# A change to a kernel

A Trainium2 kernel in raw Bass. Each change is traced through the code before it is run; then its result is given, and at the end why.

## The inputs

The reference program's inputs, by name, type and shape:

~~~text
L0_attn_x: float32 [4, 1024, 256]
L0_attn_Wq: float32 [256, 256]
L0_attn_bq: float32 [256]
L0_attn_Wk: float32 [256, 256]
L0_attn_bk: float32 [256]
L0_attn_Wv: float32 [256, 256]
L0_attn_bv: float32 [256]
L0_attn_W1: float32 [256, 256]
L0_attn_b1: float32 [256]
L0_attn_W2: float32 [1024, 256]
L0_attn_b2: float32 [1024]
L0_attn_W3: float32 [256, 1024]
L0_attn_b3: float32 [256]
L0_ffn_Wq: float32 [256, 256]
L0_ffn_Wk: float32 [256, 256]
L0_ffn_Wv: float32 [256, 256]
L0_ffn_Wo: float32 [256, 256]
L0_ffn_g1: float32 [256]
L0_ffn_b1: float32 [256]
L0_ffn_g2: float32 [256]
L0_ffn_b2: float32 [256]
L0_ffn_Wg: float32 [256, 8]
L0_ffn_W1: float32 [8, 256, 128]
L0_ffn_W2: float32 [8, 128, 256]
~~~

## The kernel

This version passes the check below. Parts that the changes do not touch are left out, as marked.

~~~python
from contextlib import ExitStack
import concourse.bass as bass
from concourse import mybir
ACT = mybir.ActivationFunctionType
ALU = mybir.AluOpType
AX = mybir.AxisListType
F32 = mybir.dt.float32
F32R = mybir.dt.float32r
BF16 = mybir.dt.bfloat16
U32 = mybir.dt.uint32
P = 128
B, S, D = 4, 1024, 256
HID = 1024
NH, DK = 16, 16
NE, EH = 8, 128
T = S // P
K = D // P
HALF = 512
C = S // HALF
TH = T // C
M2 = HID // P
# ... lines 22 to 29 stand in the diff
class Signal:
    def __init__(self, ctx, nc, name, per, credit=0):
        self.sem, self.per, self.credit = nc.alloc_semaphore(name), per, credit
    def at(self, b, n, more=0):
        n += self.credit
        assert n > 0
        return b * self.per + more + n
# ... lines 37 to 78 left out
    def tile_stats(self, dve, b, t, src):
        dve.bn_stats(self.stats[:, t, :], src).then_inc(self.stats_done.sem, 1)
    def half_moments(self, dve, b, c):
        dve.wait_ge(self.stats_done.sem, self.stats_done.at(b, TH * c + TH))
        dve.sem_inc(self.stats_seen, 1)
        for t in range(TH * c, TH * c + TH):
            dve.bn_aggr(self.mean_var[:, t, :], self.stats[:, t, :]).then_inc(self.moments_done.sem, 1)
        dve.wait_ge(self.moments_done.sem, self.moments_done.at(b, TH * c + TH))
        dve.tensor_scalar(self.var_eps[:, TH * c:TH * c + TH], self.mean_var[:, TH * c:TH * c + TH, 1],
                          LN_EPS, None, ALU.add).then_inc(self.eps_added.sem, 1)
    def half_rstd(self, pool, b, c):
        pool.wait_ge(self.eps_added.sem, self.eps_added.at(b, c + 1))
        half = slice(TH * c, TH * c + TH)
        pool.tensor_tensor(self.rstd[:, half], self.var_eps[:, half], self.mhalf[:, 0:TH],
                           ALU.pow).then_inc(self.rstd_ready.sem, 1)
    def wait_rstd(self, eng, b, c):
        eng.wait_ge(self.rstd_ready.sem, self.rstd_ready.at(b, c + 1))
    def normalise(self, dve, t, dst, src):
        return dve.tensor_scalar(dst, src, self.mean_var[:, t, 0:1], self.rstd[:, t:t + 1],
                                 ALU.subtract, ALU.mult)
def three_products(pe, out, w, m, first, last):
    pe.matmul(out, w[0], m[0], start=first, stop=False)
    pe.matmul(out, w[0], m[1], start=False, stop=False)
    return pe.matmul(out, w[1], m[0], start=False, stop=last)
def cosine_block(nc, outer, ident, mhalf, x, x1, weights, b_qk, b_v, b_1, b_2, b_3):
    wqk, wv, w1, w2, w3 = weights
    with ExitStack() as ctx:
        def sb(name, shape, dt=F32):
            return ctx.enter_context(nc.sbuf_tensor(name, shape, dt))
        def signal(name, per, credit=0):
            return Signal(ctx, nc, name, per, credit)
# ... lines 110 to 114 left out
        x_res = qk[:, 0:T // 2, :].rearrange("p t (u d) -> p (t u) d", u=2)
        xn = qk[:, T // 2:T, :].rearrange("p t (u d) -> p (t u) d", u=2)
        xT = pair("xT", [P, K, S])
# ... lines 118 to 121 left out
        oT = pair("oT", [P, K, HALF])
# ... lines 123 to 135 left out
        banks = ctx.enter_context(nc.psum_tensor("banks", [P, 8, HALF], F32))
        X, Y = 0, 4
# ... lines 138 to 154 left out
        v_ready = signal("v_ready", T // 2)
# ... lines 156 to 167 left out
        den_inverted = signal("den_inverted", T)
        o_done = signal("o_done", T)
        oT_ready = signal("oT_ready", 2 * K)
        oT_hi = signal("oT_hi", 2 * K)
        oT_lo = signal("oT_lo", 2 * K)
# ... lines 173 to 187 left out
        x1b = x1.rearrange("b (t p) d -> b p t d", p=P)
# ... lines 189 to 200 left out
            def batch(b, last):
                if not last:
                    sp.wait_ge(x_normed.sem, x_normed.at(b, T))
                    load_x(b + 1)
                sp.wait_ge(qkT_ready.sem, qkT_ready.at(b, 4 * K))
                sp.dma_start(x_res, xb[b]).then_inc(xres_loaded.sem, 16)
                for c in range(C):
                    sp.wait_ge(x1_done.sem, x1_done.at(b, TH * c + TH))
                    sp.dma_start(x1b[b, :, TH * c:TH * c + TH, :], tok[:, TH * c:TH * c + TH, :])\
                        .then_inc(x1_stored[c].sem, 16)
# ... lines 211 to 220 left out
            def batch(b, last):
                for c in range(C):
                    pool.wait_ge(floored.sem, floored.at(b, c + 1))
                    half = slice(TH * c, TH * c + TH)
                    pool.tensor_tensor(rnorm[:, half, :], ssq_floor[:, half, :],
                                       mhalf[:, 0:2 * TH].rearrange("p (t u) -> p t u", u=2),
                                       ALU.pow).then_inc(rnorm_ready.sem, 1)
                if not last:
                    for c in range(C):
                        ln_in.half_rstd(pool, b + 1, c)
                for c in range(C):
                    ln_out.half_rstd(pool, b, c)
# ... lines 233 to 345 left out
            def input_rows(b):
                for c in range(C):
                    dve.wait_ge(x_loaded[c].sem, x_loaded[c].at(b, 16))
                    for t in range(TH * c, TH * c + TH):
                        ln_in.tile_stats(dve, b, t, x_in[:, t, :])
                    ln_in.half_moments(dve, b, c)
                for c in range(C):
                    ln_in.wait_rstd(dve, b, c)
                    for t in range(TH * c, TH * c + TH):
                        ln_in.normalise(dve, t, xn[:, t, :], x_in[:, t, :]).then_inc(x_normed.sem, 1)
# ... lines 356 to 415 left out
        def _(pe):
# ... lines 417 to 492 left out
            with pe.Fori(0, B) as b:
# ... lines 494 to 521 left out
                for n in range(4 * K):
                    c, which, k = n // (2 * K), n // K % 2, n % K
# ... lines 524 to 544 left out
def expert_block(nc, ident, mhalf, x1, out, weights, wg_in, cols):
    wqk, wv, wo, w1, w2 = weights
    with ExitStack() as ctx:
        def sb(name, shape, dt=F32):
            return ctx.enter_context(nc.sbuf_tensor(name, shape, dt))
        def signal(name, per, credit=0):
            return Signal(ctx, nc, name, per, credit)
# ... lines 552 to 576 stand in the diff
        neg_lo = sb("neg_lo", [T, 2, P], BF16)
# ... lines 578 to 591 left out
        cwT = sb("cwT", [TH * NE, C, P])
# ... lines 593 to 601 stand in the diff
        ln_o = LayerNorm(ctx, nc, "ln_o", mhalf)
        STEPS, STEP_GAP = 19, 6
        NST, NM, NMT = 2 * T, T + 1, NH * (T + 1)
        consts = nc.alloc_semaphore("b_consts_loaded")
        prepared = nc.alloc_semaphore("b_buffers_prepared")
        taken = {eng: nc.alloc_semaphore(f"wait_taken_{eng}") for eng in ("sp", "pool", "dve", "pe")}
        x1_loaded = [signal(f"b_x1_loaded{c}", 16) for c in range(C)]
        z_done = signal("z_done", T)
        a_normed = signal("a_normed", T)
# ... lines 611 to 613 left out
        f_lo = signal("f_lo", 2 * K, 2)
        NQ = 2 * K * C
        qk_ready = signal("b_qk_ready", NQ)
        part1_done = signal("part1_done", NQ)
# ... lines 618 to 628 stand in the diff
        neg_hi_done = signal("neg_hi_done", NH, 2)
        neg_lo_done = signal("neg_lo_done", NH, 2)
        st_ready = signal("st_ready", NH * NST)
# ... lines 632 to 645 stand in the diff
        xfT_ready = signal("xfT_ready", 2 * K)
# ... lines 647 to 659 left out
        up_done = signal("up_done", C * NE, C * NE)
        up_hi = signal("up_hi", C * NE)
        up_lo = signal("up_lo", C * NE)
        down_ready = signal("down_ready", T)
# ... lines 664 to 670 stand in the diff
        def m_index(q):
# ... lines 672 to 675 left out
        def _(sp):
# ... lines 677 to 692 stand in the diff
                        sp.wait_ge(st_ready.sem, st_ready.at(b, NST * (j + 1), i * HPI * NST))
                        sp.sem_inc(taken["sp"], 1)
# ... lines 695 to 736 stand in the diff
                        sp.wait_ge(cw_spread.sem, cw_spread.at(b, c))
# ... lines 738 to 750 stand in the diff
        def _(pool):
            for sig in (neg_hi_done, neg_lo_done):
                pool.sem_inc(sig.sem, sig.credit)
# ... lines 754 to 766 stand in the diff
                                   neg_hi[:, slot % 2, :]).then_inc(shift_loaded[slot].sem, 16)
            def negate_max(b, i, j, ring):
                slot = j % HPI
                pool.wait_ge(max_read.sem, max_read.at(b, ring, i * HPI * NM))
# ... lines 771 to 782 left out
            def head_values(b, i, j):
                pool.wait_ge(pv_done.sem, pv_done.at(b, 4 * (j - 1), i * HPI * 4))
                pool.sem_inc(taken["pool"], 1)
                first = i * HPI * DK + j * DK
                pool.tensor_copy(vh[:, j % 2, :, 0:DK], v[:, :, bass.ds(first, DK)]).then_inc(vh_ready.sem, 1)
            def heads(b, i, last):
                for j in range(HPI):
                    if not (last and j == HPI - 1):
# ... lines 791 to 807 stand in the diff
                    pool.wait_ge(cw_row_loaded.sem, cw_row_loaded.at(b, 16 * (c + 1)))
                    if c > 0:
                        pool.wait_ge(up_done.sem, up_done.at(b, NE * c))
                    pool.sem_inc(taken["pool"], 1)
# ... lines 812 to 820 stand in the diff
                act.wait_ge(st_ready.sem, st_ready.at(b, NST * j + n + 1, i * HPI * NST))
                if n % 4 == 0:
                    act.wait_ge(pv_done.sem, pv_done.at(b, 4 * j + n // 4 - 3, i * HPI * 4))
# ... lines 824 to 837 stand in the diff
                    c, k = divmod(n, K)
                    act.wait_ge(xT_ready.sem, xT_ready.at(b, n + 1))
                    act.wait_ge(f_lo.sem, f_lo.at(b, n - 1))
                    act.activation(f32[:, n % 2, :], banks[:, X + n, :], ACT.Identity, bias=col["b1"][:, k:k + 1],
                                   scale=col["g1"][:, k:k + 1]).then_inc(f_done.sem, 1)
                    act.wait_ge(f_done.sem, f_done.at(b, n + 1))
                    act.activation(xT[0][:, k, HALF * c:HALF * c + HALF], f32[:, n % 2, :], ACT.Copy)\
                        .then_inc(f_hi.sem, 1)
# ... lines 846 to 866 stand in the diff
                        act.wait_ge(xfT_ready.sem, xfT_ready.at(b, n + 1))
                        act.activation(xf32[:, k, :], banks[:, (X, Y)[c] + k, :], ACT.Identity,
                                       bias=col["b2"][:, k:k + 1], scale=col["g2"][:, k:k + 1]).then_inc(xf_done.sem, 1)
# ... lines 870 to 878 left out
                    for n in range(NE * c, NE * c + NE):
                        act.wait_ge(up_done.sem, up_done.at(b, n + 1))
# ... lines 881 to 890 stand in the diff
                dve.wait_ge(neg_lo_done.sem, neg_lo_done.at(b, head - 1, i * HPI))
                dve.tensor_scalar(neg[:, head % 2, :], banks[0:T, 2 * (step % 2), 0:P], -1.0, None, ALU.mult)\
                    .then_inc(max_read.sem, 1)
            def tile_maximum(b, i, head, q, done):
                step = done - 1
# ... lines 896 to 924 stand in the diff
                    dve.tensor_tensor(z[:, t, :], banks[:, (X, Y)[c] + t % 4, 0:D], z[:, t, :], ALU.add)\
                        .then_inc(x2_done.sem, 1)
                    dve.wait_ge(x2_done.sem, x2_done.at(b, t + 1))
                    ln_m.tile_stats(dve, b, t, z[:, t, :])
# ... lines 929 to 938 left out
            def choose_experts(b, c):
                half, done = slice(TH * c, TH * c + TH), STEPS * c
# ... lines 941 to 995 left out
            def block_rows(b, tiles):
                for t in tiles:
                    dve.wait_ge(down_ready.sem, down_ready.at(b, t + 1))
                    dve.tensor_tensor(xn[:, t, :], banks[:, Y + t % 4, 0:D], z[:, t, :], ALU.add)\
                        .then_inc(y_done.sem, 1)
                    dve.wait_ge(y_done.sem, y_done.at(b, t + 1))
                    ln_o.tile_stats(dve, b, t, xn[:, t, :])
            def block_output(b, c):
# ... lines 1004 to 1035 stand in the diff
                    dve.wait_ge(f_hi.sem, f_hi.at(b, n + 1))
                    dve.tensor_tensor(xT[1][:, k, half], f32[:, n % 2, :], xT[0][:, k, half].bitcast(F32),
                                      ALU.subtract).then_inc(f_lo.sem, 1)
                for n in range(NQ + 1):
                    if n < NQ:
# ... lines 1041 to 1054 stand in the diff
                for q in range(T):
                    tile_maximum(b, 0, 1, q, T + 1 + q + 1)
# ... lines 1057 to 1064 stand in the diff
                expert_input_lo(b, 0)
# ... lines 1066 to 1074 left out
                ln_o.half_moments(dve, b, 0)
                expert_hidden(b, 1)
                block_output(b, 0)
# ... lines 1078 to 1092 stand in the diff
                    mm = pe.matmul(banks[:, 2 * pair_of + c, :], q_stack[0:STACK, slot, P * q:P * q + P],
                                   k_stack[0:STACK, slot, HALF * c:HALF * c + HALF], start=True, stop=True)
                mm.then_inc(max_ready.sem, 1)
            def transpose_maxima(b, i, head, done, need):
# ... lines 1097 to 1099 left out
            def transposed_scores(b, i, j, n):
                kt, c, slot = n // C, n % C, j
# ... lines 1102 to 1105 left out
                rows = STACK + SHIFT_ROWS
                pe.matmul(banks[:, ST + n % 2, :], k_stack[0:rows, slot, P * kt:P * kt + P],
                          q_stack[0:rows, slot, HALF * c:HALF * c + HALF], start=True, stop=True)\
                    .then_inc(st_ready.sem, 1)
            def weigh_values(b, i, j, g):
                pe.wait_ge(exp_done.sem, exp_done.at(b, NST * j + 4 * g + 4, i * HPI * NST))
# ... lines 1112 to 1122 stand in the diff
                    base, more = RING_0 + NM * j, not (last and j >= HPI - 2)
# ... lines 1124 to 1143 left out
            def project_attention(b, c):
# ... lines 1145 to 1154 stand in the diff
                pe.wait_ge(x2_done.sem, x2_done.at(b, TH * (c + 1)))
# ... lines 1156 to 1208 left out
            with pe.Fori(0, B) as b:
                for n in range(2 * K):
                    c, k = divmod(n, K)
                    if n == 0:
                        pe.wait_ge(up_done.sem, up_done.at(b, 0))
# ... lines 1214 to 1220 stand in the diff
                    if n == 0:
                        pe.wait_ge(y_done.sem, y_done.at(b, 0))
                    if n < C:
                        pe.wait_ge(f_lo.sem, f_lo.at(b, K * (n + 1)))
                    if n >= 4:
                        pe.wait_ge(rest_done.sem, rest_done.at(b, n - 3))
                    for k in range(K):
                        first = D * which + P * m
# ... lines 1229 to 1255 stand in the diff
                gate_rows(b, 0)
# ... lines 1257 to 1265 left out
def build(nc, a, out):
    x = a["x"]
    x1 = nc.dram_tensor("x1_rows", [B, S, D], F32).ap()
    with ExitStack() as ctx:
        ident = ctx.enter_context(nc.sbuf_tensor("ident", [P, P], F32))
        mhalf = ctx.enter_context(nc.sbuf_tensor("minus_half", [P, 2 * T], F32))
        def rows(w):
# ... lines 1273 to 1275 left out
        with nc.cleanup_on_exit(), ExitStack() as inner:
            wqk, wv, w1 = (pair(inner, n, [P, K, w]) for n, w in (("wqk", 2 * D), ("wv", D), ("w1", D)))
# ... lines 1278 to 1282 left out
        with ExitStack() as inner:
            wqk, wv, wo = (pair(inner, n, [P, K, w]) for n, w in (("uqk", 2 * D), ("uv", D), ("uo", D)))
# ... lines 1285 to 1311 left out
~~~

## The check

Each version is built for the chip and then run in the instruction-level simulator with its race detector on. The run must end, and the outputs must be finite and agree with the reference within bounds. A version can fail by a data race, a semaphore race, a deadlock, NaN or inf, wrong values, a read of memory that it has not written, or a refusal by the build. The simulator fills memory that was never written with NaN and refuses most reads of bytes that still belong to an earlier tile.

## Change 1, to the kernel above

~~~diff
--- before.py
+++ after.py
@@ -22,8 +22,10 @@
 LN_EPS = 1e-5
 NORM_FLOOR = 1e-24
 PARTS = 3
-STACK = 6 * DK
+NPOS = 6
+STACK = NPOS * DK
 SHIFT_ROWS = 2
+QUARTER = S // 4
 HPI = 4
 VW = 32
 LAST_M = 9
@@ -552,25 +554,28 @@
         def pair(name, shape):
             return sb(f"{name}_hi", shape, F32R), sb(f"{name}_lo", shape, F32R)
         z = sb("z", [P, T, D])
+        z_next = sb("z_next", [P, T, D])
         xn = sb("xn", [P, T, D])
         cut = pair("cut", [P, NE * HALF])
         xT = [m[:, 0:K * S].rearrange("p (k s) -> p k s", k=K) for m in cut]
-        oT = [m[:, K * S:2 * K * S].rearrange("p (c k s) -> p c k s", c=C, k=K) for m in cut]
+        oT = [m[:, K * S:2 * K * S].rearrange("p (k s) -> p k s", k=K) for m in cut]
         hidden = [m[:, :].rearrange("p (e s) -> p e s", e=NE) for m in cut]
         v = sb("v_rows", [P, T, D])
         vh = sb("v_head", [P, 2, T, VW])
         f32 = sb("f32_b", [P, 2, HALF])
-        parts = sb("parts", [P, 2, PARTS, HALF], BF16)
         q_stack = sb("q_stack", [P, HPI, S], BF16)
         k_stack = sb("k_stack", [P, HPI, S], BF16)
-        probs = sb("probs", [P, 4 * 4, HALF])
+        probs = sb("probs", [P, 2 * T, HALF])
+        parts = probs[:, 0:2 * K * PARTS, :].bitcast(BF16).rearrange("p (n a) s -> p n a s", a=PARTS)
         cw_all = probs[:, 0:8, :].rearrange("p n s -> p (n s)")
         cw_row = probs[:, 8:16, :].rearrange("p n s -> p (n s)")
-        o_out = sb("o_out", [P, 2, HALF])
-        o_in = sb("o_in", [P, 4, K, HALF])
-        xf32 = sb("xf32", [P, K, HALF])
+        o_out = sb("o_out", [P, 2, QUARTER])
+        inv_out = sb("inv_out", [P, 2, QUARTER])
+        o_num = sb("o_num", [P, K, S])
+        o_inv = sb("o_inv", [P, K, S])
+        xf32 = o_num[:, 0, :].rearrange("p (k s) -> p k s", k=K)
+        x_res = o_inv[:, :, :].rearrange("p k (t d) -> p (k t) d", d=D)
         xfT = pair("xfT", [P, K, HALF])
-        x_res = sb("x_res", [P, TH, D])
         maxima = sb("maxima", [P, 2, T])
         neg = sb("neg", [T, 2, P])
         neg_hi = sb("neg_hi", [T, 2, P], BF16)
@@ -593,9 +598,10 @@
         banks = ctx.enter_context(nc.psum_tensor("banks_b", [P, 8, HALF], F32))
         X, Y = 0, 4
         ST, PV = 4, 6
-        q_dram = nc.dram_tensor("q_parts", [B, D, PARTS, S], BF16).ap()
-        k_dram = nc.dram_tensor("k_parts", [B, D, PARTS, S], BF16).ap()
-        o_dram = nc.dram_tensor("o_parts", [B, NH, P, HALF], F32).ap()
+        q_dram = nc.dram_tensor("q_parts", [B, D, NPOS, S], BF16).ap()
+        k_dram = nc.dram_tensor("k_parts", [B, D, NPOS, S], BF16).ap()
+        o_dram = nc.dram_tensor("o_rows", [B, NH, VW, S], F32).ap()
+        inv_dram = nc.dram_tensor("inv_rows", [B, NH, S], F32).ap()
         ln_z = LayerNorm(ctx, nc, "ln_z", mhalf)
         ln_a = LayerNorm(ctx, nc, "ln_a", mhalf)
         ln_m = LayerNorm(ctx, nc, "ln_m", mhalf)
@@ -618,11 +624,12 @@
         rest_done = signal("rest_done", NQ)
         part2_done = signal("part2_done", NQ)
         part3_done = signal("part3_done", NQ)
-        parts_stored = [signal(f"parts_stored{n}", 16 * NQ // 2, 16) for n in range(2)]
+        parts_stored = signal("parts_stored", 16 * 3 * 2 * K)
+        z_copied = signal("z_copied", 1)
         v_ready = signal("b_v_ready", T // 2)
         v_copied = signal("v_copied", T // 2)
         vh_ready = signal("vh_ready", NH)
-        stack_loaded = [signal(f"stack_loaded{n}", 6 * 16 * NH // HPI) for n in range(HPI)]
+        stack_loaded = [signal(f"stack_loaded{n}", 2 * 16 * NH // HPI) for n in range(HPI)]
         shift_loaded = [signal(f"shift_loaded{n}", 2 * 16 * NH // HPI, 32 * (n >= HPI - 2)) for n in range(HPI)]
         max_ready = signal("max_ready", NMT)
         max_read = signal("max_read", NMT, 2)
@@ -632,14 +639,12 @@
         exp_done = signal("exp_done", NH * NST, 2)
         pv_done = signal("pv_done", 4 * NH, 8)
         o_copied = signal("o_copied", NH, 2)
-        o_stored = [signal(f"o_stored{n}", 16 * NH // 2, 16) for n in range(2)]
-        o_loaded = signal("o_loaded", C * 16 * 8)
-        num_summed = signal("num_summed", C)
-        den_summed = signal("den_summed", C)
-        den_inverted = signal("b_den_inverted", C)
-        o_divided = signal("o_divided", C)
-        oT_hi = signal("b_oT_hi", C)
-        oT_lo = signal("b_oT_lo", C)
+        inverted = signal("inverted", NH, 2)
+        o_stored = [signal(f"o_stored{n}", 32 * NH // 2, 32) for n in range(2)]
+        o_loaded = signal("o_loaded", 16 * 2 * K)
+        o_divided = [signal(f"o_divided{k}", C) for k in range(K)]
+        oT_hi = signal("b_oT_hi", K * C)
+        oT_lo = signal("b_oT_lo", K * C)
         wo_ready = signal("wo_ready", T)
         x2_done = signal("x2_done", T)
         m_normed = signal("m_normed", T)
@@ -664,7 +669,7 @@
         y_done = signal("y_done", T, T)
         y_normed = signal("y_normed", T)
         out_done = signal("out_done", T)
-        res_loaded = signal("res_loaded", 16 * C)
+        res_loaded = signal("res_loaded", 16)
         out_stored = [signal(f"out_stored{c}", 16, 16) for c in range(C)]
         x1b = x1.rearrange("b (t p) d -> b p t d", p=P)
         outb = out.rearrange("b (t p) d -> b p t d", p=P)
@@ -677,16 +682,23 @@
             for n in cols:
                 sp.dma_start(col[n][:, :], cols[n]).then_inc(consts, 16)
             sp.dma_start(wg[:, :, :], wg_in.rearrange("(k p) e -> p k e", p=P)).then_inc(consts, 16)
+            def load_x1(b):
+                for c in range(C):
+                    sp.dma_start(z_next[:, TH * c:TH * c + TH, :], x1b[b, :, TH * c:TH * c + TH, :])\
+                        .then_inc(x1_loaded[c].sem, 16)
+            def store_parts(b, m, which):
+                own = parts[:, 2 * m + which, :, :]
+                sources = ((own, own[:, 0:2, :], own[:, 0:1, :]) if which else
+                           (own[:, 0:1, :].to_broadcast([P, 3, S]), own[:, 1:2, :].to_broadcast([P, 2, S]),
+                            own[:, 2:3, :]))
+                sp.wait_ge(part3_done.sem, part3_done.at(b, (2 * m + which + 1) * C))
+                for first, many, src in zip((0, 3, 5), (3, 2, 1), sources):
+                    sp.dma_start((q_dram, k_dram)[which][b, P * m:P * m + P, first:first + many, :], src)\
+                        .then_inc(parts_stored.sem, 16)
             def load_stack(b, slot, row):
-                first = 0
-                for part, many in ((0, 3), (1, 2), (2, 1)):
-                    rows = slice(first, first + DK * many)
-                    sp.dma_start(q_stack[rows, slot, :], q_dram[b, bass.ds(row, DK), part:part + 1, :]
-                                 .rearrange("r p s -> p r s").to_broadcast([many, DK, S]))\
-                        .then_inc(stack_loaded[slot].sem, 16)
-                    sp.dma_start(k_stack[rows, slot, :], k_dram[b, bass.ds(row, DK), 0:many, :]
-                                 .rearrange("r p s -> p r s")).then_inc(stack_loaded[slot].sem, 16)
-                    first += DK * many
+                for stack, rows in ((q_stack, q_dram), (k_stack, k_dram)):
+                    sp.dma_start(stack[0:STACK, slot, :], rows[b, bass.ds(row, DK), :, :]
+                                 .rearrange("r a s -> (r a) s")).then_inc(stack_loaded[slot].sem, 16)
             def heads(b, i, last):
                 for j in range(HPI):
                     if not last:
@@ -695,42 +707,44 @@
                         load_stack(b, j, i * HPI * DK + (HPI + j) * DK)
                     sp.wait_ge(o_copied.sem, o_copied.at(b, j + 1, i * HPI))
                     sp.sem_inc(taken["sp"], 1)
-                    sp.dma_start(o_dram[b, i * HPI + j], o_out[:, j % 2, :]).then_inc(o_stored[j % 2].sem, 16)
-            with sp.Fori(0, B) as b:
-                for c in range(C):
-                    sp.wait_ge(y_done.sem, y_done.at(b, TH * (c + 1) - T))
-                    sp.dma_start(z[:, TH * c:TH * c + TH, :], x1b[b, :, TH * c:TH * c + TH, :])\
-                        .then_inc(x1_loaded[c].sem, 16)
-                for n in range(NQ):
-                    m, which, c = n // (2 * C), n // C % 2, n % C
-                    sp.wait_ge(part3_done.sem, part3_done.at(b, n + 1))
-                    sp.dma_start((q_dram, k_dram)[which][b, P * m:P * m + P, :, HALF * c:HALF * c + HALF],
-                                 parts[:, n % 2, :, :]).then_inc(parts_stored[n % 2].sem, 16)
-                    if n == 2 * C - 1:
-                        for u in range(2):
-                            sp.wait_ge(parts_stored[u].sem, parts_stored[u].at(b, 16 * (n + 1) // 2))
+                    sp.dma_start(o_dram[b, i * HPI + j].rearrange("d (u s) -> u d s", u=4), o_out[:, j % 2, :])\
+                        .then_inc(o_stored[j % 2].sem, 16)
+                    sp.wait_ge(inverted.sem, inverted.at(b, j + 1, i * HPI))
+                    sp.sem_inc(taken["sp"], 1)
+                    sp.dma_start(inv_dram[b, i * HPI + j].rearrange("(u s) -> u s", u=4),
+                                 inv_out[DK:P:VW, j % 2, :]).then_inc(o_stored[j % 2].sem, 16)
+            def load_o(b, k):
+                for u in range(2):
+                    sp.wait_ge(o_stored[u].sem, o_stored[u].at(b, 32 * NH // 2 * (k + 1) // K))
+                sp.sem_inc(taken["sp"], 1)
+                some = slice(NH // K * k, NH // K * (k + 1))
+                sp.dma_start(o_num[:, k, :], o_dram[b, some, 0:DK, :]).then_inc(o_loaded.sem, 16)
+                sp.dma_start(o_inv[:, k, :], inv_dram[b, some, :].rearrange("h (o s) -> h o s", o=1)
+                             .to_broadcast([NH // K, DK, S]))\
+                    .then_inc(o_loaded.sem, 16)
+            def batch(b, last):
+                for m in range(K):
+                    for which in range(2):
+                        store_parts(b, m, which)
+                    if m == 0:
+                        sp.wait_ge(parts_stored.sem, parts_stored.at(b, 16 * 3 * 2))
                         sp.sem_inc(taken["sp"], 1)
                         for slot in range(HPI):
                             load_stack(b, slot, slot * DK)
-                for u in range(2):
-                    sp.wait_ge(parts_stored[u].sem, parts_stored[u].at(b, 16 * NQ // 2))
+                sp.wait_ge(parts_stored.sem, parts_stored.at(b, 16 * 3 * 2 * K))
                 sp.sem_inc(taken["sp"], 1)
+                if not last:
+                    sp.wait_ge(z_copied.sem, z_copied.at(b, 1))
+                    sp.sem_inc(taken["sp"], 1)
+                    load_x1(b + 1)
                 with sp.Fori(0, NH // HPI - 1) as i:
                     heads(b, i, False)
+                load_o(b, 0)
                 heads(b, NH // HPI - 1, True)
-                for u in range(2):
-                    sp.wait_ge(o_stored[u].sem, o_stored[u].at(b, 16 * NH // 2))
-                sp.sem_inc(taken["sp"], 1)
-                for c in range(C):
-                    if c > 0:
-                        sp.wait_ge(oT_lo.sem, oT_lo.at(b, c))
-                    for odd in range(2):
-                        row = VW * (2 * c + odd)
-                        for k in range(K):
-                            some = o_dram[b, NH // K * k:NH // K * (k + 1)]
-                            sp.dma_start(o_in[:, odd, k, :], some[:, row:row + DK, :]).then_inc(o_loaded.sem, 16)
-                            sp.dma_start(o_in[:, 2 + odd, k, :], some[:, row + DK:row + DK + 1, :]
-                                         .to_broadcast([NH // K, DK, HALF])).then_inc(o_loaded.sem, 16)
+                load_o(b, 1)
+                for k in range(K):
+                    sp.wait_ge(o_divided[k].sem, o_divided[k].at(b, C))
+                sp.dma_start(x_res, x1b[b]).then_inc(res_loaded.sem, 16)
                 for c in range(C):
                     sp.wait_ge(cwT_copied.sem, cwT_copied.at(b, c + 1))
                     if c > 0:
@@ -738,13 +752,13 @@
                     sp.dma_start(cw_row[0:1, :].rearrange("o (r p) -> o r p", p=P), cwT[:, c, :])\
                         .then_inc(cw_row_loaded.sem, 16)
                 for c in range(C):
-                    if c > 0:
-                        sp.wait_ge(out_done.sem, out_done.at(b, TH * c))
-                    sp.dma_start(x_res[:, :, :], x1b[b, :, TH * c:TH * c + TH, :]).then_inc(res_loaded.sem, 16)
-                for c in range(C):
                     sp.wait_ge(out_done.sem, out_done.at(b, TH * c + TH))
                     sp.dma_start(outb[b, :, TH * c:TH * c + TH, :], xn[:, TH * c:TH * c + TH, :])\
                         .then_inc(out_stored[c].sem, 16)
+            load_x1(0)
+            with sp.Fori(0, B - 1) as b:
+                batch(b, False)
+            batch(B - 1, True)
             for c in range(C):
                 sp.wait_ge(out_stored[c].sem, out_stored[c].at(B - 1, 16))
         @block.gpsimd
@@ -754,13 +768,11 @@
             pool.memset(q_stack[96:P, :, :], 0.0).then_inc(prepared, 1)
             pool.memset(k_stack[96:P, :, :], 1.0).then_inc(prepared, 1)
             pool.wait_ge(prepared, 2)
-            pool.memset(vh[:, :, :, :], 0.0).then_inc(prepared, 1)
-            pool.wait_ge(prepared, 3)
-            pool.memset(vh[:, :, :, DK:DK + 1], 1.0).then_inc(prepared, 1)
+            pool.memset(vh[:, :, :, :], 1.0).then_inc(prepared, 1)
             pool.iota(lane[:, :, :], [[0, TH], [1, NE]], base=0, channel_multiplier=0,
                       allow_small_or_imprecise_dtypes=True).then_inc(prepared, 1)
             pool.memset(neg_hi[:, :, :], 0.0).then_inc(prepared, 1)
-            pool.wait_ge(prepared, 6)
+            pool.wait_ge(prepared, 5)
             for slot in range(HPI - 2, HPI):
                 for row in (STACK, STACK + 1):
                     pool.dma_start(q_stack[row:row + 1, slot, :].rearrange("o (t p) -> o t p", p=P),
@@ -791,17 +803,26 @@
                         done = RING_0 + NM * j + (3 if not (last and j == HPI - 2) else 1)
                         negate_max(b, i, j + 1, done)
                         head_values(b, i, j + 1)
-            with pool.Fori(0, B) as b:
-                for c in range(C):
-                    ln_z.half_rstd(pool, b, c)
-                for c in range(C):
-                    ln_a.half_rstd(pool, b, c)
+            def divide(b, k, c):
+                half = slice(HALF * c, HALF * c + HALF)
+                pool.wait_ge(o_loaded.sem, o_loaded.at(b, 16 * 2 * (k + 1)))
+                pool.tensor_tensor(o_num[:, k, half], o_num[:, k, half], o_inv[:, k, half], ALU.mult)\
+                    .then_inc(o_divided[k].sem, 1)
+            def input_rows(b):
+                for ln in (ln_z, ln_a):
+                    for c in range(C):
+                        ln.half_rstd(pool, b, c)
+            def batch(b, last):
+                negate_max(b, 0, 0, T + 1)
                 pool.wait_ge(v_copied.sem, v_copied.at(b, T // 2))
                 head_values(b, 0, 0)
-                negate_max(b, 0, 0, T + 1)
                 with pool.Fori(0, NH // HPI - 1) as i:
                     heads(b, i, False)
                 heads(b, NH // HPI - 1, True)
+                for c in range(C):
+                    divide(b, 0, c)
+                if not last:
+                    input_rows(b + 1)
                 for c in range(C):
                     ln_m.half_rstd(pool, b, c)
                 for c in range(C):
@@ -812,9 +833,13 @@
                     pool.partition_broadcast(cw_all, cw_row[0:1, :], channels=P).then_inc(cw_spread.sem, 1)
                 for c in range(C):
                     ln_o.half_rstd(pool, b, c)
+            input_rows(0)
+            with pool.Fori(0, B - 1) as b:
+                batch(b, False)
+            batch(B - 1, True)
         @block.scalar
         def _(act):
-            for sig in (exp_done, o_copied, *parts_stored, *o_stored):
+            for sig in (exp_done, o_copied, *o_stored):
                 act.sem_inc(sig.sem, sig.credit)
             act.wait_ge(consts, 16 * (len(cols) + 1))
             def exponential(b, i, j, n):
@@ -824,14 +849,21 @@
                 act.activation(probs[:, n, :], banks[:, ST + n % 2, :], ACT.Exp).then_inc(exp_done.sem, 1)
             def copy_o(b, i, j):
                 act.wait_ge(pv_done.sem, pv_done.at(b, 4 * (j + 1), i * HPI * 4))
-                act.wait_ge(o_stored[j % 2].sem, o_stored[j % 2].at(b, 16 * (j // 2), i * 16 * HPI // 2))
-                act.activation(o_out[:, j % 2, :], banks[:, PV + j % 2, :], ACT.Copy).then_inc(o_copied.sem, 1)
+                act.wait_ge(o_stored[j % 2].sem, o_stored[j % 2].at(b, 32 * (j // 2), i * 32 * HPI // 2))
+                act.activation(o_out[:, j % 2, :], banks[:, PV + j % 2, 0:QUARTER], ACT.Copy).then_inc(o_copied.sem, 1)
+            def attention_hi(b, k):
+                for c in range(C):
+                    half = slice(HALF * c, HALF * c + HALF)
+                    act.wait_ge(o_divided[k].sem, o_divided[k].at(b, c + 1))
+                    act.activation(oT[0][:, k, half], o_num[:, k, half], ACT.Copy).then_inc(oT_hi.sem, 1)
             def heads(b, i, last):
                 for j in range(HPI):
                     for n in range(NST):
                         exponential(b, i, j, n)
                         if n == 4 and j > 0:
                             copy_o(b, i, j - 1)
+                        if last and j == HPI - 1 and n == 7:
+                            attention_hi(b, 0)
                 copy_o(b, i, HPI - 1)
             with act.Fori(0, B) as b:
                 for n in range(2 * K):
@@ -846,21 +878,22 @@
                 for n in range(NQ):
                     scale = DK ** -0.5 if n // C % 2 == 0 else 1.0
                     act.wait_ge(qk_ready.sem, qk_ready.at(b, n + 1))
-                    act.wait_ge(parts_stored[n % 2].sem, parts_stored[n % 2].at(b, 16 * (n // 2)))
-                    act.activation(parts[:, n % 2, 0, :], banks[:, Y + n % 4, :], ACT.Copy, scale=scale)\
+                    half = slice(HALF * (n % C), HALF * (n % C) + HALF)
+                    act.activation(parts[:, n // C, 0, half], banks[:, Y + n % 4, :], ACT.Copy, scale=scale)\
                         .then_inc(part1_done.sem, 1)
                     act.wait_ge(rest_done.sem, rest_done.at(b, n + 1))
-                    act.activation(parts[:, n % 2, 1, :], f32[:, n % 2, :], ACT.Copy).then_inc(part2_done.sem, 1)
+                    act.activation(parts[:, n // C, 1, half], f32[:, n % 2, :], ACT.Copy).then_inc(part2_done.sem, 1)
                 for n in range(T // 2):
                     act.wait_ge(v_ready.sem, v_ready.at(b, n + 1))
-                    act.activation(v[:, 2 * n:2 * n + 2, :], banks[:, X + n, :].rearrange("p (u d) -> p u d", u=2),
+                    act.activation(v[:, 2 * n:2 * n + 2, :], banks[:, Y + n, :].rearrange("p (u d) -> p u d", u=2),
                                    ACT.Copy).then_inc(v_copied.sem, 1)
+                act.wait_ge(y_done.sem, y_done.at(b, 0))
+                act.activation(z[:, :, :], z_next[:, :, :], ACT.Copy).then_inc(z_copied.sem, 1)
+                act.wait_ge(parts_stored.sem, parts_stored.at(b, 16 * 3 * 2 * K))
                 with act.Fori(0, NH // HPI - 1) as i:
                     heads(b, i, False)
                 heads(b, NH // HPI - 1, True)
-                for c in range(C):
-                    act.wait_ge(o_divided.sem, o_divided.at(b, c + 1))
-                    act.activation(oT[0][:, c, :, :], o_in[:, 1, :, :], ACT.Copy).then_inc(oT_hi.sem, 1)
+                attention_hi(b, 1)
                 for c in range(C):
                     for k in range(K):
                         n = K * c + k
@@ -881,10 +914,10 @@
                         act.activation(hidden[0][:, n % NE, :], f32[:, n % 2, :], ACT.Copy).then_inc(up_hi.sem, 1)
         @block.vector
         def _(dve):
-            for sig in (f_lo, max_read, up_done, y_done):
+            for sig in (f_lo, max_read, up_done, y_done, inverted):
                 dve.sem_inc(sig.sem, sig.credit)
             dve.wait_ge(consts, 16 * (len(cols) + 1))
-            dve.wait_ge(prepared, 6)
+            dve.wait_ge(prepared, 5)
             def negated_maxima(b, i, head, done):
                 step = done - 1
                 dve.wait_ge(max_ready.sem, max_ready.at(b, done, i * HPI * NM))
@@ -896,29 +929,50 @@
                 dve.wait_ge(max_ready.sem, max_ready.at(b, done, i * HPI * NM))
                 dve.tensor_reduce(maxima[:, head % 2, q:q + 1], banks[:, 2 * (step % 2):2 * (step % 2) + 2, :],
                                   AX.XY, ALU.max).then_inc(max_read.sem, 1)
+            def invert(b, i, j):
+                dve.wait_ge(pv_done.sem, pv_done.at(b, 4 * (j + 1), i * HPI * 4))
+                dve.wait_ge(o_stored[j % 2].sem, o_stored[j % 2].at(b, 32 * (j // 2), i * 32 * HPI // 2))
+                dve.reciprocal(inv_out[:, j % 2, :], banks[:, PV + j % 2, 0:QUARTER]).then_inc(inverted.sem, 1)
             def heads(b, i, last):
                 for j in range(HPI):
                     base, more = RING_0 + NM * j, not (last and j >= HPI - 2)
                     for q in range(T):
                         if more:
                             tile_maximum(b, i, j + 2, q, base + m_index(q) + 1)
+                        if q == 4 and j > 0 and not (last and j == HPI - 1):
+                            invert(b, i, j - 1)
                         if q == 1 and not (last and j == HPI - 1):
                             negated_maxima(b, i, j + 1, base + (3 if more else 1))
-            def attention_out(b, c):
-                dve.wait_ge(o_loaded.sem, o_loaded.at(b, 16 * 8 * (c + 1)))
-                dve.tensor_tensor(o_in[:, 2, :, :], o_in[:, 2, :, :], o_in[:, 3, :, :], ALU.add)\
-                    .then_inc(den_summed.sem, 1)
-                dve.tensor_tensor(o_in[:, 0, :, :], o_in[:, 0, :, :], o_in[:, 1, :, :], ALU.add)\
-                    .then_inc(num_summed.sem, 1)
-                dve.wait_ge(den_summed.sem, den_summed.at(b, c + 1))
-                dve.reciprocal(o_in[:, 3, :, :], o_in[:, 2, :, :]).then_inc(den_inverted.sem, 1)
-                dve.wait_ge(den_inverted.sem, den_inverted.at(b, c + 1))
-                dve.wait_ge(num_summed.sem, num_summed.at(b, c + 1))
-                dve.tensor_tensor(o_in[:, 1, :, :], o_in[:, 0, :, :], o_in[:, 3, :, :], ALU.mult)\
-                    .then_inc(o_divided.sem, 1)
-                dve.wait_ge(oT_hi.sem, oT_hi.at(b, c + 1))
-                dve.tensor_tensor(oT[1][:, c, :, :], o_in[:, 1, :, :], oT[0][:, c, :, :].bitcast(F32), ALU.subtract)\
-                    .then_inc(oT_lo.sem, 1)
+                if not last:
+                    invert(b, i, HPI - 1)
+            def divide(b, k, c):
+                half = slice(HALF * c, HALF * c + HALF)
+                dve.wait_ge(o_loaded.sem, o_loaded.at(b, 16 * 2 * (k + 1)))
+                dve.tensor_tensor(o_num[:, k, half], o_num[:, k, half], o_inv[:, k, half], ALU.mult)\
+                    .then_inc(o_divided[k].sem, 1)
+            def attention_lo(b, k, c):
+                half = slice(HALF * c, HALF * c + HALF)
+                dve.wait_ge(oT_hi.sem, oT_hi.at(b, C * k + c + 1))
+                dve.tensor_tensor(oT[1][:, k, half], o_num[:, k, half], oT[0][:, k, half].bitcast(F32),
+                                  ALU.subtract).then_inc(oT_lo.sem, 1)
+            def input_rows(b):
+                for c in range(C):
+                    dve.wait_ge(x1_loaded[c].sem, x1_loaded[c].at(b, 16))
+                    for t in range(TH * c, TH * c + TH):
+                        ln_z.tile_stats(dve, b, t, z_next[:, t, :])
+                    ln_z.half_moments(dve, b, c)
+                for c in range(C):
+                    ln_z.wait_rstd(dve, b, c)
+                    for t in range(TH * c, TH * c + TH):
+                        ln_z.normalise(dve, t, z_next[:, t, :], z_next[:, t, :]).then_inc(z_done.sem, 1)
+                    for t in range(TH * c, TH * c + TH):
+                        dve.wait_ge(z_done.sem, z_done.at(b, t + 1))
+                        ln_a.tile_stats(dve, b, t, z_next[:, t, :])
+                    ln_a.half_moments(dve, b, c)
+                for c in range(C):
+                    ln_a.wait_rstd(dve, b, c)
+                    for t in range(TH * c, TH * c + TH):
+                        ln_a.normalise(dve, t, v[:, t, :], z_next[:, t, :]).then_inc(a_normed.sem, 1)
             def second_residual(b, c):
                 for t in range(TH * c, TH * c + TH):
                     dve.wait_ge(wo_ready.sem, wo_ready.at(b, t + 1))
@@ -1004,32 +1058,14 @@
                 ln_o.wait_rstd(dve, b, c)
                 for t in range(TH * c, TH * c + TH):
                     ln_o.normalise(dve, t, xn[:, t, :], xn[:, t, :]).then_inc(y_normed.sem, 1)
-                dve.wait_ge(res_loaded.sem, res_loaded.at(b, 16 * (c + 1)))
+                dve.wait_ge(res_loaded.sem, res_loaded.at(b, 16))
                 for t in range(TH * c, TH * c + TH):
                     dve.wait_ge(y_normed.sem, y_normed.at(b, t + 1))
-                    dve.tensor_tensor(xn[:, t, :], xn[:, t, :], x_res[:, t % TH, :], ALU.add)\
+                    dve.tensor_tensor(xn[:, t, :], xn[:, t, :], x_res[:, t, :], ALU.add)\
                         .then_inc(out_done.sem, 1)
             for sig in out_stored:
                 dve.sem_inc(sig.sem, sig.credit)
-            with dve.Fori(0, B) as b:
-                for c in range(C):
-                    dve.wait_ge(x1_loaded[c].sem, x1_loaded[c].at(b, 16))
-                    for t in range(TH * c, TH * c + TH):
-                        ln_z.tile_stats(dve, b, t, z[:, t, :])
-                    ln_z.half_moments(dve, b, c)
-                for c in range(C):
-                    ln_z.wait_rstd(dve, b, c)
-                    for t in range(TH * c, TH * c + TH):
-                        ln_z.normalise(dve, t, z[:, t, :], z[:, t, :]).then_inc(z_done.sem, 1)
-                    for t in range(TH * c, TH * c + TH):
-                        dve.wait_ge(z_done.sem, z_done.at(b, t + 1))
-                        ln_a.tile_stats(dve, b, t, z[:, t, :])
-                    ln_a.half_moments(dve, b, c)
-                for c in range(C):
-                    ln_a.wait_rstd(dve, b, c)
-                    dve.wait_ge(out_stored[c].sem, out_stored[c].at(b, 0))
-                    for t in range(TH * c, TH * c + TH):
-                        ln_a.normalise(dve, t, xn[:, t, :], z[:, t, :]).then_inc(a_normed.sem, 1)
+            def batch(b, last):
                 for n in range(2 * K):
                     c, k = divmod(n, K)
                     half = slice(HALF * c, HALF * c + HALF)
@@ -1041,14 +1077,18 @@
                         scale = DK ** -0.5 if n // C % 2 == 0 else 1.0
                         if n < 2:
                             dve.wait_ge(f_lo.sem, f_lo.at(b, 2 * K))
+                        else:
+                            dve.wait_ge(part3_done.sem, part3_done.at(b, n - 1))
+                        half = slice(HALF * (n % C), HALF * (n % C) + HALF)
                         dve.wait_ge(part1_done.sem, part1_done.at(b, n + 1))
                         dve.scalar_tensor_tensor(out=f32[:, n % 2, :], in0=banks[:, Y + n % 4, :], scalar=scale,
-                                                 in1=parts[:, n % 2, 0, :], op0=ALU.mult, op1=ALU.subtract)\
+                                                 in1=parts[:, n // C, 0, half], op0=ALU.mult, op1=ALU.subtract)\
                             .then_inc(rest_done.sem, 1)
                     if n > 0:
+                        own = parts[:, (n - 1) // C, :, HALF * ((n - 1) % C):HALF * ((n - 1) % C) + HALF]
                         dve.wait_ge(part2_done.sem, part2_done.at(b, n))
-                        dve.tensor_tensor(parts[:, (n - 1) % 2, 2, :], f32[:, (n - 1) % 2, :],
-                                          parts[:, (n - 1) % 2, 1, :], ALU.subtract).then_inc(part3_done.sem, 1)
+                        dve.tensor_tensor(own[:, 2, :], f32[:, (n - 1) % 2, :], own[:, 1, :], ALU.subtract)\
+                            .then_inc(part3_done.sem, 1)
                 for q in range(T):
                     tile_maximum(b, 0, 0, q, q + 1)
                 negated_maxima(b, 0, 0, T + 1)
@@ -1057,8 +1097,19 @@
                 with dve.Fori(0, NH // HPI - 1) as i:
                     heads(b, i, False)
                 heads(b, NH // HPI - 1, True)
-                attention_out(b, 0)
-                attention_out(b, 1)
+                if not last:
+                    dve.wait_ge(vh_ready.sem, vh_ready.at(b, NH))
+                    input_rows(b + 1)
+                invert(b, NH // HPI - 1, HPI - 2)
+                for c in range(C):
+                    attention_lo(b, 0, c)
+                invert(b, NH // HPI - 1, HPI - 1)
+                for c in range(C):
+                    divide(b, 1, c)
+                for c in range(C):
+                    attention_lo(b, 1, c)
+                for c in range(C):
+                    dve.wait_ge(out_stored[c].sem, out_stored[c].at(b, 0))
                 second_residual(b, 0)
                 expert_input(b, 0)
                 second_residual(b, 1)
@@ -1078,15 +1129,19 @@
                 block_rows(b, range(TH, T))
                 ln_o.half_moments(dve, b, 1)
                 block_output(b, 1)
+            input_rows(0)
+            with dve.Fori(0, B - 1) as b:
+                batch(b, False)
+            batch(B - 1, True)
         @block.tensor
         def _(pe):
             for sig in (pv_done,):
                 pe.sem_inc(sig.sem, sig.credit)
-            pe.wait_ge(prepared, 6)
+            pe.wait_ge(prepared, 5)
             def max_tile(b, i, head, q, done):
                 slot, pair_of = head % HPI, (done - 1) % 2
                 if q == 0:
-                    pe.wait_ge(stack_loaded[slot].sem, stack_loaded[slot].at(b, 96 * (head // HPI + 1), i * 96))
+                    pe.wait_ge(stack_loaded[slot].sem, stack_loaded[slot].at(b, 32 * (head // HPI + 1), i * 32))
                 if done > 2:
                     pe.wait_ge(max_read.sem, max_read.at(b, done - 2, i * HPI * NM))
                 for c in range(C):
@@ -1112,11 +1167,13 @@
                 if g == 0:
                     pe.wait_ge(vh_ready.sem, vh_ready.at(b, j + 1, i * HPI))
                     pe.wait_ge(o_copied.sem, o_copied.at(b, j - 1, i * HPI))
-                for n in range(4 * g, 4 * g + 4):
-                    kt, c = n // C, n % C
-                    row = VW * (2 * c + kt % 2)
-                    mm = pe.matmul(banks[row:row + VW, PV + j % 2, :], vh[:, j % 2, kt, :], probs[:, n, :],
-                                   start=kt < 2, stop=kt >= T - 2)
+                    pe.wait_ge(inverted.sem, inverted.at(b, j - 1, i * HPI))
+                for kt in (2 * g, 2 * g + 1):
+                    for u in range(4):
+                        first = QUARTER * (u % 2)
+                        mm = pe.matmul(banks[VW * u:VW * u + VW, PV + j % 2, 0:QUARTER], vh[:, j % 2, kt, :],
+                                       probs[:, C * kt + u // 2, first:first + QUARTER],
+                                       start=kt == 0, stop=kt == T - 1)
                 mm.then_inc(pv_done.sem, 1)
             def heads(b, i, last):
                 for j in range(HPI):
@@ -1145,10 +1202,10 @@
                 for t in range(TH * c, TH * c + TH):
                     q = t % TH
                     if q == 0:
-                        pe.wait_ge(oT_lo.sem, oT_lo.at(b, c + 1))
+                        pe.wait_ge(oT_lo.sem, oT_lo.at(b, C + c + 1))
                     for k in range(K):
                         mm = three_products(pe, banks[:, (X, Y)[c] + q, 0:D],
-                                            [w[:, c, k, P * q:P * q + P] for w in oT], [m[:, k, :] for m in wo],
+                                            [w[:, k, P * t:P * t + P] for w in oT], [m[:, k, :] for m in wo],
                                             k == 0, k == K - 1)
                     mm.then_inc(wo_ready.sem, 1)
             def expert_input(b, c):
@@ -1214,7 +1271,7 @@
                     pe.wait_ge(a_normed.sem, a_normed.at(b, TH * c + TH))
                     for q in range(TH):
                         mm = pe.transpose(banks[:, X + n, P * q:P * q + P],
-                                          xn[:, TH * c + q, P * k:P * k + P], ident[:, :])
+                                          v[:, TH * c + q, P * k:P * k + P], ident[:, :])
                     mm.then_inc(xT_ready.sem, 1)
                 for n in range(NQ):
                     m, which, c = n // (2 * C), n // C % 2, n % C
@@ -1229,27 +1286,29 @@
                         mm = three_products(pe, banks[:, Y + n % 4, :], [w[:, k, first:first + P] for w in wqk],
                                             [x[:, k, HALF * c:HALF * c + HALF] for x in xT], k == 0, k == K - 1)
                     mm.then_inc(qk_ready.sem, 1)
-                for n in range(T // 2):
-                    for u in range(2):
-                        t = 2 * n + u
-                        for k in range(K):
-                            mm = three_products(pe, banks[:, X + n, D * u:D * u + D],
-                                                [w[:, k, P * t:P * t + P] for w in xT], [m[:, k, :] for m in wv],
-                                                k == 0, k == K - 1)
-                    mm.then_inc(v_ready.sem, 1)
-                pe.wait_ge(v_copied.sem, v_copied.at(b, T // 2))
-                pe.wait_ge(rest_done.sem, rest_done.at(b, NQ))
-                for q in range(T):
-                    max_tile(b, 0, 0, q, q + 1)
+                for t in range(T):
+                    max_tile(b, 0, 0, t, t + 1)
+                    n, u = divmod(t, 2)
+                    if u == 0:
+                        pe.wait_ge(rest_done.sem, rest_done.at(b, NQ - 4 + n + 1))
+                    for k in range(K):
+                        mm = three_products(pe, banks[:, Y + n, D * u:D * u + D],
+                                            [w[:, k, P * t:P * t + P] for w in xT], [m[:, k, :] for m in wv],
+                                            k == 0, k == K - 1)
+                    if u == 1:
+                        mm.then_inc(v_ready.sem, 1)
                 transpose_maxima(b, 0, 0, T + 1, T)
                 for q in range(T):
                     max_tile(b, 0, 1, q, T + 1 + q + 1)
+                pe.wait_ge(v_copied.sem, v_copied.at(b, T // 2))
+                pe.sem_inc(taken["pe"], 1)
                 with pe.Fori(0, NH // HPI - 1) as i:
                     heads(b, i, False)
                 heads(b, NH // HPI - 1, True)
                 pe.wait_ge(max_read.sem, max_read.at(b, NMT))
                 pe.wait_ge(exp_done.sem, exp_done.at(b, NH * NST))
                 pe.wait_ge(o_copied.sem, o_copied.at(b, NH))
+                pe.wait_ge(inverted.sem, inverted.at(b, NH))
                 project_attention(b, 0)
                 project_attention(b, 1)
                 expert_input(b, 0)
~~~

### Trace

1. The hunks, in order.
 - Constants: NPOS, and QUARTER = 256.
 - Buffers: `z_next`, `inv_out`, `o_num` and `o_inv` are new. `parts` becomes a view of `probs`, `xf32` a view of `o_num`, `x_res` a view of `o_inv`. `oT` is regrouped.
 - DRAM layouts change, with `inv_dram` new.
 - Signals: one `parts_stored`; `z_copied`, `inverted` and `o_divided[k]` new; `o_stored` becomes 32 per head.
 - sp: `load_x1`, `store_parts`, `load_stack`, `load_o`, last batch peeled.
 - pool: `prepared` 5, `divide`, early `input_rows(b + 1)`.
 - act: quarter-width `copy_o`, `attention_hi`, copy to `z`.
 - dve: `invert`, `divide`, `attention_lo`, early input rows into `v`.
 - pe: v products in banks 4–7 between max tiles, PV products in quadrants.

2. Space. Removed per partition: parts 6 KiB, o_in 16, xf32 4, x_res 4, o_out 4 = 34 KiB. Added: z_next 8, o_num 8, o_inv 8, o_out 2, inv_out 2 = 28 KiB. The total shrinks.

3. Does the parts view fit? `probs[:, 0:12, :]` as BF16 is [P,12,1024], split into n=4, a=3. For n=0,1 the index `n // C` is 0 (q, m=0); for n=6,7 it is 3 (k, m=1). `store_parts` uses 2m+which and waits part3_done (2m+which+1)*2, that is 2, 4, 6, 8. The q positions are 0,0,0,1,1,2 and the k positions 0,1,2,0,1,0. Both stacks use row r*6+a, so the six products match. Rows total 96 = STACK.

4. Can exponentials overwrite parts before they are stored? ACT waits parts_stored 192(b+1) before its heads. SP issues six DMAs, waits 96, later waits 192; no DMA after the first six is issued before the 96 is met. In the next batch parts overwrite `cw_all`, but ACT waits qk_ready, which follows f_lo from DVE after its block rows. Ordered.

5. f32 slot reuse: at n=2 DVE waits part3_done 1, so part3(0) has read f32 slot 0. At n=7 it waits 6. ACT's read of the slot precedes through part2_done. The added wait is exact.

6. PSUM for v. Bank Y+n last held qk tile 4+n; PE waits rest_done NQ-4+n+1 = 5 to 8, and that DVE read follows ACT's through part1_done. Max tiles use banks 0–3, last read as xT before f_lo. Scores and PV take 4–7 only after v_copied 4. `transpose_maxima` at T+1 uses bank 0, unaffected by the v copies.

7. PV layout. For g=0, kt=0,1 and u=0..3, output rows 32u, column half `u // 2`, quarter `u % 2`; this reads probs 0..3. For g=3, kt=6,7 reads 12..15. exp_done 4g+4 covers these. Four groups in one bank are in different quadrants; the Trainium skill's PSUM page says clearing is by bank × quadrant. Vh is 1.0 in columns 16–31, so partition 32u+16 holds the denominator. `inv_out[16:128:32]` gives four rows of 256, and `d (u s) -> u d s` puts s=256u in the right place.

8. Is a PV slot overwritten early? Head h waits o_copied h-1 and inverted h-1, each with credit 2, so heads through h-2 are read. Head 15 needs head 13 inverted, done by DVE in j=2. Head 14 may stay pending.

9. ACT and DVE on one PV bank: `copy_o` and `invert` wait the same pv_done count and neither waits for the other. Both only read banks[:, PV+j%2, 0:256], so the values and memory have no read/write or write/write conflict. The skill's PSUM page does, however, state that two engines reading one bank × quadrant at once collide on hardware. Nothing printed prevents overlap; whether the simulator's detector counts two reads is not shown. This remains an open risk.

10. o_stored. Credit 32; head h waits 32*(h//2)+32. Head 2 waits 64, meaning both stores of head 0. The next store in that slot needs ACT to have passed the same count, so mixed completions cannot satisfy DVE's wait falsely. The buffers `o_out` and `inv_out` are safe. `load_o(b,0)` waits 160 = credit plus four heads per slot, heads 0–7.

11. Could load_o(1) supply increments for the wait of 32? It needs head 15 stored; `copy_o(15)` follows `attention_hi(b,0)`, which waits `o_divided[0]`, which waits the first 32. Closed through ACT. The loaded rows are 8 heads × 16 = 128, matching wo's k.

12. Is there a cycle at the tail? ACT in head 15 at n=7 waits for Pool's divide. Pool needs its heads and load_o(0); SP issues that before the last `heads`. DVE runs `input_rows(b + 1)` first, needing Pool's rstd, which follows the divide. z_next was loaded after z_copied. Then invert(14), attention_lo(0), invert(15); SP stores 14 and 15 and issues load_o(1); DVE divides, ACT converts, DVE subtracts. Every wait has an earlier supplier.

13. Does a mid-loop invert block PE? DVE stops at q=4 for head j-1. PE may run up to two max tiles ahead. Lines 1124–1143, which place the last PV group, are left out; ACT waits for that same group after its n=4, so it is issued by about there.

14. Early rows into `v`: DVE waits vh_ready 16, so Pool's last read of v is done. PE transposes v before the v products, and ACT overwrites v only after v_ready. z_next is read by ACT after a_normed reached PE; SP reloads after z_copied. `z` is overwritten after y_done(b,0). Residual reads follow ACT's later exp_done through PE and wo_ready. xn is written only after the moved out_stored waits.

15. Aliases. xf32 overwrites o_num[:,0] after wo, which waited oT_lo 3 or 4, covering k=0. x_res overwrites o_inv after both o_divided counts; all eight tiles fit. The next load_o follows out_done. oT occupies the second half of cut, beside xT.

16. Counts. `prepared` has memset ×3, iota, neg_hi = 5. Stack loads are 2*16 per head; PE waits 32*(head//4+1). The smallest `at` argument, inverted with j=0, is 1. Reciprocals of numerator rows go unused unless exactly zero, which real data should not give.

17. Weighing. Waits cover every write, alias and DMA count traced. The riskiest new write is into `v` for batch b+1, closed by `dve.wait_ge(vh_ready.sem, vh_ready.at(b, NH))`. The remaining doubt is the unordered ACT/DVE pair of reads on a PV bank, which would surface as a bank conflict if counted. The forecast leans to a pass.

Verdict before the run: it passes the check (chance of passing: 66 in 100).

### Result

The version failed with a data race.

~~~text
PsumBankConflict: PSUM bank conflict (core 0): DVE READ(banks_b) and the earlier Activation READ(banks_b) both use PSUM bank 7, partitions 0-31, and nothing orders them: the earlier instruction is Activation instruction #539 and engine DVE is only synchronized with Activation instructions through #538.
Prior Instruction I-4156 : ACT Activation wait:S[o_stored1]>=R[Activation_tmp_4100] out=[dt.float32@o_out_set+256:[[512, 128], [1, 256]]] in=[dt.float32@banks_b_set+3584:[[4096, 128], [1, 256]], 0, 1, 0] func=ActivationFunctionType.Copy  update:S[o_copied]++1
Current Instruction I-5051 : DVE Reciprocal wait:S[o_stored1]>=R[DVE_tmp_5031] out=[dt.float32@inv_out_set+256:[[512, 128], [1, 256]]] in=[dt.float32@banks_b_set+3584:[[4096, 128], [1, 256]]]  update:S[inverted]++1
~~~

## Trying a fix

Step 9 found it: `copy_o`, Activation #539, and `invert`, the DVE Reciprocal, both read bank 7; DVE is synchronized only through Activation #538. The repair here is to order the reads. `invert` runs second if it waits for `o_copied`; ACT need not wait for DVE before its remaining exponentials.

~~~diff
--- before.py
+++ after.py
@@ -933,4 +933,5 @@
                 dve.wait_ge(pv_done.sem, pv_done.at(b, 4 * (j + 1), i * HPI * 4))
                 dve.wait_ge(o_stored[j % 2].sem, o_stored[j % 2].at(b, 32 * (j // 2), i * 32 * HPI // 2))
+                dve.wait_ge(o_copied.sem, o_copied.at(b, j + 1, i * HPI))
                 dve.reciprocal(inv_out[:, j % 2, :], banks[:, PV + j % 2, 0:QUARTER]).then_inc(inverted.sem, 1)
             def heads(b, i, last):
~~~

The wait, credit included, counts head j's own copy, so the reciprocal follows it; PE's waits for `o_copied` and `inverted` guard the bank's next write. The copy needs score n = 4, which PE likely issues before the max tile that DVE leaves waiting at q = 4. At the tail, `copy_o` for head 15 needs only suppliers already traced. The left-out PE order, or a second conflict that this one hid, remains the risk. Chance of passing: 82 in 100.

The patched version passed the check.

The run confirms that ordering `invert` behind `copy_o` closes the conflict and that the added wait does not deadlock in the check; no chip run was made. The patch cures the fault and keeps the whole change. It gives up the overlap of the two reads, and DVE now also waits in `invert` for the ACT instructions that stand before `copy_o`. The `pv_done` wait in `invert` is now redundant, since `copy_o` takes the same one first. That PE issues score n = 4 early enough was a guess at left-out lines, marked as likely.

## Why change 1 failed

The rule that decides the case is on the Trainium skill's PSUM page: two engines may not access one bank × quadrant at once, reads against reads included. A shared wait on PE's `pv_done` does not order the two readers.

Before the change only `copy_o` read these banks there; the reciprocal read `o_in` in SBUF. On a chip, overlapping reads would raise `PSUM_COLLISION`, status 1004, with mostly wrong data for the readers.

The trace in hindsight. Step 9 found the exact pair and bank, and correctly saw that "neither waits for the other". It then set the pair aside with "no read/write or write/write conflict" and "whether the simulator's detector counts two reads is not shown". The ordinary memory-race rule was applied to a bank, although the PSUM page cited in that step includes reads against reads. The check runs a race detector, though its list of failures does not name bank conflicts. With two identical waits and no order between the readers, a failure was the better forecast. Step 17 kept the pair as a doubt and still forecast a pass, although no line closed it.

Step 13 closed on "it is issued by about there", a guess about left-out lines that should have stayed open. The patched version leans on those lines too, and its pass shows no deadlock there in the check. Step 16's "unless exactly zero" is wrong: SP stores only `inv_out[DK:P:VW, j % 2, :]`, so the reciprocals of numerator rows go unused whatever their value. The other numbers recount correctly: 34 against 28 KiB, 160 for `load_o(b, 0)`, 3 and 4 for `oT_lo`. Step 8 is sound for PE's overwrite of a PV bank, but ordering PE behind both readers does not order the readers.

To carry over. When a change gives a second engine a read of a PSUM bank × quadrant that another engine already reads, look for a wait, or a chain of waits, that orders the two readers; a shared wait on the producer orders neither against the other, and two unordered reads of one bank × quadrant by different engines count as a conflict.
